# A change to a kernel

A Trainium2 kernel in Tile for eight cores. Each change is traced through the code before it is run; then its result is given, and at the end why.

## The inputs

From the reference program:

~~~python
kernel_name = 'mk_audio_tower_d1_tok_audfeat1024_r4_ddba73'
~~~

The reference program's inputs, by name, type and shape, before any split over the cores:

~~~text
x: bfloat16 [16, 256, 128]
L0_tok_W: bfloat16 [256, 640]
L0_tok_b: bfloat16 [256]
L0_tok_gamma: bfloat16 [256]
L0_tok_beta: bfloat16 [256]
L0_tok_running_mean: bfloat16 [256]
L0_tok_running_var: bfloat16 [256]
L0_attn_Wq: bfloat16 [256, 256]
L0_attn_Wk: bfloat16 [256, 256]
L0_attn_Wv: bfloat16 [256, 256]
L0_attn_Wo: bfloat16 [256, 256]
L0_attn_bo: bfloat16 [256]
L0_attn_rel_emb: bfloat16 [32, 16]
L0_ffn_w_gate: bfloat16 [768, 256]
L0_ffn_w_up: bfloat16 [768, 256]
L0_ffn_w_down: bfloat16 [256, 768]
~~~

## The kernel

This version passes the check below. Parts that the changes do not touch are left out, as marked.

~~~python
import math
from contextlib import ExitStack
import numpy as np
import ml_dtypes
from concourse import mybir
import concourse.bass as bass
from concourse.libnrt import logical_to_physical_core_id, get_dma_mask_from_physical, PhysicalAddress
BF = mybir.dt.bfloat16
F32 = mybir.dt.float32
I16 = mybir.dt.int16
I32 = mybir.dt.int32
U16 = mybir.dt.uint16
A = mybir.AluOpType
X = mybir.AxisListType.X
AF = mybir.ActivationFunctionType
ET = mybir.EngineType
T = 252
H = 126
LINE = 384
TW = 256
MASK = -1.0e30
PVN = 128
ORDER = [0, 2, 4, 1, 6, 3, 5, 7]
POS = {hh: i for i, hh in enumerate(ORDER)}
RMIN, RMAX, BMAX = 1.0e-30, 1.0e10, 20.0
FLOOR = 1e-12 * 32767.0
def input_shard_spec():
    r = ("core_a", "core_b", "hbm")
    return {
        "x": (r, None, None),
        "L0_ffn_w_gate": (None, r),
        "L0_ffn_w_up": (None, r),
        "L0_ffn_w_down": (r, None),
    }
def _buckets(n):
    d = np.arange(n)
    large = 16 + (np.log(np.maximum(d, 1).astype(np.float32) / np.float32(16))
                  / np.float32(math.log(128 / 16)) * np.float32(16)).astype(np.int32)
    return np.where(d < 16, d, np.minimum(large, 31))
def _consts():
    c = np.zeros((128, 130), np.float32)
    c[:, 0:128] = np.eye(128)
    for p in range(128):
        c[p, 128 + (p // 16) % 2] = 1.0
    o = np.zeros((33, LINE), np.float32)
    b = _buckets(256)
    for j in range(LINE):
        d = T - 1 - j
        o[b[d] if d >= 0 else 32, j] = 1.0
    return c.astype(ml_dtypes.bfloat16), o.astype(ml_dtypes.bfloat16)
def raw(ap, offset, dims):
    return bass.AP(tensor=ap.tensor, offset=ap.offset + offset, ap=[list(ap.ap[0])] + [list(d) for d in dims])
def kernel(tc, ins, outs):
    nc = tc.nc
    out = outs[0]
    V, S, G, PE = nc.vector, nc.scalar, nc.gpsimd, nc.tensor
    c1, c2 = _consts()
    cdram = nc.inline_tensor(c1, name="kident")
    odram = nc.inline_tensor(c2, name="konehot")
    group = [list(range(8))]
    with tc.sbuf_pool(name="w", bufs=1) as w, \
            tc.manual_schedule(engines={ET.PE, ET.Activation, ET.DVE}), \
            tc.sbuf_pool(name="dbl", bufs=6) as dbl, \
            tc.sbuf_pool(name="pep", bufs=3) as pep, \
            tc.tile_pool(name="dr", bufs=1, space=bass.MemoryType.DRAM) as dr, \
            tc.psum_pool(name="pB", bufs=2) as pB, \
            ExitStack() as banks:
        pA = [banks.enter_context(tc.psum_pool(name="pA", bufs=2))]
        def regroup(name, bufs):
            banks.close()
            pA[0] = banks.enter_context(tc.psum_pool(name=name, bufs=bufs))
        def big(name, shape=(128, 3, 512), dt=F32):
            return pA[0].tile(list(shape), dt, name=name, tag="A")
        def small(name, shape=(128, 512), dt=F32):
            return pB.tile(list(shape), dt, name=name, tag="B")
        S.preload_act_table_set("natural_log_exp_and_others")
        xt = w.tile([128, 2, 2, 128], BF, name="xt")
        nc.sync.dma_start(out=xt[:], in_=ins["x"][:, :, :].rearrange("b (p s) d -> p b s d", s=2))
        cst = w.tile([128, 130], BF, name="cst")
        nc.scalar.dma_start(out=cst[:], in_=cdram[:, :])
        wtok = w.tile([128, 2, 640], BF, name="wtok")
        wsrc = ins["L0_tok_W"][:, :].rearrange("(c p) k -> p c k", p=128)
        nc.sync.dma_start(out=wtok[:, 0], in_=wsrc[:, 0])
        nc.scalar.dma_start(out=wtok[:, 1], in_=wsrc[:, 1])
        par = w.tile([128, 5, 2], BF, name="par")
        for i, nm in enumerate(["b", "running_var", "gamma", "beta", "running_mean"]):
            nc.gpsimd.dma_start(out=par[:, i], in_=ins["L0_tok_" + nm][:].rearrange("(c p) -> p c", p=128))
        wgu = w.tile([128, 2, 6, 32], BF, name="wgu")
        nc.sync.dma_start(out=wgu[:, 0], in_=ins["L0_ffn_w_gate"][:, :].rearrange("(k p) f -> p k f", p=128))
        nc.scalar.dma_start(out=wgu[:, 1], in_=ins["L0_ffn_w_up"][:, :].rearrange("(k p) f -> p k f", p=128))
        emb = w.tile([33, 16], BF, name="emb")
        V.memset(emb[32:33], MASK)
        nc.gpsimd.dma_start(out=emb[0:32], in_=ins["L0_attn_rel_emb"][:, :])
        wqkv = w.tile([128, 2, 3, 256], BF, name="wqkv")
        for i, nm in enumerate(["Wq", "Wk", "Wv"]):
            (nc.sync, nc.scalar, nc.sync)[i].dma_start(
                out=wqkv[:, :, i], in_=ins["L0_attn_" + nm][:, :].rearrange("(c p) n -> p c n", p=128))
        onehot = w.tile([33, LINE], BF, name="onehot")
        nc.scalar.dma_start(out=onehot[:], in_=odram[:, :])
        wd = w.tile([96, 256], BF, name="wd")
        for a in range(3):
            nc.gpsimd.dma_start(out=wd[a * 32:(a + 1) * 32], in_=ins["L0_ffn_w_down"][:, a * 256:(a + 1) * 256])
        wo = w.tile([128, 2, 256], BF, name="wo")
        bo = w.tile([128, 2], BF, name="bo")
        nc.gpsimd.dma_start(out=bo[:], in_=ins["L0_attn_bo"][:].rearrange("(c p) -> p c", p=128))
        def t_(name, shape, dt, tag=None):
            return w.tile(list(shape), dt, name=name, tag=tag or name)
        ident = cst[:, 0:128]
        zero = t_("zero", [128, 512], BF)
        V.memset(zero[:], 0.0)
        wm = big("warm")
        for i in range(7):
            PE.matmul(wm[:, 0], lhsT=zero[:, 0:128], rhs=zero[:], start=True, stop=True)
        epsc = t_("epsc", [128, 1], F32)
        V.memset(epsc[:], 1e-5)
        onesm = t_("onesm", [128, 1], BF)
        V.memset(onesm[:], 1.0 / 256)
        co = t_("co", [128, 128], BF)
        V.memset(co[:], -1.0 / 256)
        vE = t_("vE", [H, 4, 384], BF)
        V.memset(vE[:], 1.0)
        cd = t_("cd", [128, 128], BF)
        V.tensor_scalar(cd[:], ident, -1.0 / 256, None, A.add)
        eo = t_("eo", [128, 2], F32)
        V.tensor_copy(eo[:], cst[:, 128:130])
        xT = t_("xT", [128, 2, 256], BF)
        pt = small("ptx", (128, 2, 2, 128), BF)
        for b in range(2):
            for s in range(2):
                PE.transpose(pt[:, b, s], xt[:, b, s], ident)
        V.tensor_copy(xT[:].rearrange("d b (p s) -> d b s p", s=2), pt[:])
        wT = t_("wT", [128, 5, 256], BF)
        for oc in range(2):
            pw = small("ptw", (128, 5, 128), BF)
            for c in range(5):
                PE.transpose(pw[:, c], wtok[:, oc, c * 128:(c + 1) * 128], ident)
            (S.copy if oc == 0 else V.tensor_copy)(wT[:, :, oc * 128:(oc + 1) * 128], pw[:])
        bnv = t_("bnv", [128, 2], F32)
        S.activation(bnv[:], par[:, 1], AF.Ln, bias=epsc[:])
        bnr = t_("bnr", [128, 2], F32)
        S.activation(bnr[:], bnv[:], AF.Exp, scale=-0.5)
        bnb = t_("bnb", [128, 2], F32)
        V.tensor_copy(bnb[:], par[:, 0])
        bnA = t_("bnA", [128, 2], F32)
        V.tensor_tensor(bnA[:], par[:, 2], bnr[:], A.mult)
        bnt = t_("bnt", [128, 2], F32)
        V.tensor_tensor(bnt[:], par[:, 4], bnA[:], A.mult)
        bnC = t_("bnC", [128, 2], F32)
        V.tensor_tensor(bnC[:], par[:, 3], bnt[:], A.subtract)
        wgq = t_("wgq", [128, 2, 6, 32], BF)
        wdq = t_("wdq", [96, 256], BF)
        class Lpbq:
            def __init__(self, src, amax, dst, n, nb, nm):
                self.src, self.dst, self.n, self.nb = src, dst, n, nb
                self.sc = t_("sc" + nm, [n, nb], F32)
                V.tensor_scalar(self.sc[:], amax[:], 1.0 / 7.0, 1e-12, A.mult, A.max)
                self.iv = t_("iv" + nm, [n, nb], F32)
                V.reciprocal(self.iv[:], self.sc[:])
                self.nf = t_("nf" + nm, [n, nb, 32], F32)
                self.ni = t_("ni" + nm, [n, nb, 32], I16)
                self.nl = t_("nl" + nm, [n, nb, 32], BF)
                G.tensor_tensor(self.nf[:], src, self.iv[:].unsqueeze(2).to_broadcast([n, nb, 32]), A.mult)
            def rest(self):
                self.round()
                self.clip()
            def round(self):
                V.tensor_copy(self.ni[:], self.nf[:])
            def clip(self):
                V.tensor_scalar(self.nl[:], self.ni[:], -8.0, 7.0, A.max, A.min)
                G.tensor_tensor(self.dst, self.nl[:], self.sc[:].unsqueeze(2).to_broadcast([self.n, self.nb, 32]), A.mult)
# ... lines 171 to 195 left out
        dline = dr.tile([16, LINE], BF, name="dline")
# ... lines 197 to 204 left out
        def stats(ic):
            for t in range(4):
                for i, src in enumerate((h, sq)):
                    PE.matmul(pst[0:H, 2 * t + i:2 * t + i + 1], lhsT=src[ic][:, t * H:(t + 1) * H], rhs=onesm[:],
                              start=(ic == 0 and t == 0 and i == 0), stop=(ic == 1), skip_group_check=True)
        wqc = t_("wqc", [128, 2, 768], BF)
        for m in range(2):
# ... lines 212 to 218 left out
            if m == 0:
                stats(0)
        def keep_busy(n, dst, rhs):
            for i in range(n):
                PE.matmul(dst, lhsT=zero[0:rhs.shape[0], 0:128], rhs=rhs, start=True, stop=True)
        mineG = t_("mineG", [16, 3072], BF)
        mineT = t_("mineT", [128, 3, 128], BF)
# ... lines 226 to 244 left out
        for g in range(4):
            for fc in range(2):
                nc.sync.dma_start(out=mgv[fc, :, :, g], in_=mineT[g * 32 + fc * 16:g * 32 + fc * 16 + 16])
        amd = t_("amd", [96, 8], F32)
        V.tensor_reduce(amd[:], wd[:].rearrange("p (b k) -> p b k", k=32), X, A.max, apply_absolute_value=True)
# ... lines 250 to 253 left out
        pr = small("pr")
        keep_busy(3, pr[:], zero[:])
        for t in range(4):
            PE.matmul(pr[:, t * H:(t + 1) * H], lhsT=r1[:, t:t + 1].to_broadcast([H, 128]), rhs=ident[0:H, 0:H],
# ... lines 258 to 267 left out
        def k_mask(c):
            for e in range(2):
                V.tensor_scalar(kT[c][e][:], kp[c][:], eo[:, e:e + 1], None, A.mult)
        for c in range(2):
            pK, pQ = big("pK"), small("pQ")
            if c == 0:
                keep_busy(3, pK[:, 0], zero[:])
            for ic in range(2):
                for i, p in ((1, pK[:, 0]), (0, pQ)):
# ... lines 277 to 282 left out
        def v_proj(b):
            pvv[b] = small(f"pvv{b}")
            for s in range(2):
                t = 2 * b + s
                for ic in range(2):
                    PE.matmul(pvv[b][0:H, s * 256:(s + 1) * 256], lhsT=hn[ic][:, t * H:(t + 1) * H],
                              rhs=wqc[:, ic, 512:768], start=(ic == 0), stop=(ic == 1))
        def v_evac(b):
            V.tensor_copy(vE[:, 2 * b:2 * b + 2, 0:272].rearrange("p s (h d) -> p s h d", d=17)[:, :, :, 0:16],
                          pvv[b][0:H].rearrange("p (s h d) -> p s h d", s=2, d=16))
# ... lines 293 to 300 left out
        recs = [t_(f"recs{i}", [128, 8, n], F32) for i, n in enumerate((1, 3, 1, 1))]
        every = [t_(f"every{t}", [H, 8, 256], BF) for t in range(4)]
        fin = [every[t][:, 0] for t in range(4)]
        with tc.collective(replica_groups=group, shared_outs=[everyG[:], everyD[:]] + [r[:, 0:8] for r in rec + recs] + [e[:] for e in every],
                           sems=19) as cc:
            OT = [[t_(f"OT{c}{b}", [128, T], BF) for b in range(2)] for c in range(2)]
# ... lines 307 to 309 left out
            UNITS = [[("K0", 0), ("K0", 2), ("K0", 4)], [("K1", 0), ("K1", 1), ("K1", 3)],
                     [("K1", 2), ("K0", 1), ("K0", 6)], [("K0", 3), ("K0", 5), ("K0", 7)]]
            def qk(u):
# ... lines 313 to 332 left out
                pes[u] = pep.tile([H, 3, 504], BF, name="pe")
                for z in ([slice(0, 3)] if u < 6 else [slice(k, k + 1) for k in range(3)]):
                    S.activation(pes[u][:, z], ps[0:H, z, 0:504], AF.Exp)
            def mul(u):
                c = u // 4
                pe = pes.pop(u)
                P = Ps[u] = dbl.tile([H, 3, 504], BF, name="P")
                def k1(k, n, hh, eng=V):
                    eng.tensor_tensor(P[:, k:k + n].rearrange("p k (e b q) -> p (k e) b q", e=2, b=2),
                                    pe[:, k:k + n].rearrange("p k (e b q) -> p (k e) b q", e=2, b=2),
                                    raw(Et[:, 8 * c + hh], H, [[TW, 2 * n], [0, 2], [1, H]]), A.mult)
                def k0(k, n, hh, step):
                    V.tensor_tensor(P[:, k:k + n].rearrange("p k (b q) -> p k b q", b=2),
                                    pe[:, k:k + n].rearrange("p k (b q) -> p k b q", b=2),
                                    raw(Et[:, 8 * c + hh], 0, [[step * TW, n], [0, 2], [1, T]]), A.mult)
# ... lines 348 to 364 left out
            AT = {job: (u, k) for u in range(4) for k, job in enumerate(UNITS[u])}
# ... lines 366 to 381 left out
            def norm(c):
                av = [accs[c][b][0:H].rearrange("p (Q x) -> p Q x", Q=2)[:, :, 0:136].rearrange("p Q (h d) -> p Q h d", d=17)
                      for b in range(2)]
                rs = [dbl.tile([H, 2, 8, 1], F32, name=f"rs{b}") for b in range(2)]
                for b in range(2):
                    V.reciprocal(rs[b][:], av[b][:, :, :, 16:17])
                    G.tensor_copy(rsum[:, 2 * c + b], rs[b][:].rearrange("p Q h o -> p (Q h o)"))
                for b in range(2):
                    V.tensor_tensor(On[c][b][:].rearrange("p Q (h d) -> p Q h d", d=16), av[b][:, :, :, 0:16],
                                    rs[b][:].to_broadcast([H, 2, 8, 16]), A.mult)
            phb, pod = {}, {}
            def turn(c, b):
                for Q in range(2):
                    PE.transpose(pod[c, b][:, Q * H:(Q + 1) * H], On[c][b][:, Q], ident[0:H, 0:H])
            def evac(c, b, f):
                f(raw(OT[c][b][:], T - 1, [[-1, T]]), pod[c, b][:, 0:T])
            def residual(b):
                for s in range(2):
                    t = 2 * b + s
                    for ic in range(2):
                        PE.matmul(phb[b][0:H, s * 256 + ic * 128:s * 256 + (ic + 1) * 128], lhsT=hb[ic][:, t * H:(t + 1) * H],
                                  rhs=ident, start=(s == 0 and ic == 0), stop=False, skip_group_check=True)
            def oproj(c, b):
                for s in range(2):
                    PE.matmul(phb[b][0:H, s * 256:(s + 1) * 256], lhsT=OT[c][b][:, s * H:(s + 1) * H], rhs=wo[:, c],
                              start=False, stop=(c == 1), skip_group_check=True)
            def open_out(b, nm):
                p = big(nm, (128, 3, 1024), BF)
                phb[b] = p[:, 0].bitcast(F32)
                return p
            def turn_first(p):
                for b in range(2):
                    pod[0, b] = p[:, 2, b * 512:(b + 1) * 512]
                    turn(0, b)
            def turn_second(b, f):
                pod[1, b] = small("pot", (128, 1024), BF)
                turn(1, b)
                evac(1, b, f)
# ... lines 420 to 427 left out
            pv(0, 1, [])
            keep_busy(4, accs[0][0][:, 0:512], zero[:])
            mul(1)
            inc = cc.remote_dma_broadcast_einops(
                everyG[:].rearrange_multi_partition("(r p) f -> r p f", p=16), mineG[:],
                remote_sem=cc.sems[0], repeat="R p f -> S R p f")
            cc.wait_inc(cc.sems[0], inc, acquire=[everyG[:]])
            pv(0, 1, [0, 2, 4])
            qk(3)
            pv(0, 0, [0, 2])
            mul(2)
            qk(4)
            pv(0, 0, [4, 1, 6])
            pv(0, 1, [1, 6])
            mul(3)
            qk(5)
            pv(0, 0, [3, 5, 7])
            pv(0, 1, [3, 5, 7])
            mul(4)
            norm(0)
            qk(6)
            qk(7)
            pv(1, 1, [0, 2, 4])
            mul(5)
            pv(1, 0, [0, 2])
            mul(6)
            pv(1, 0, [4])
            for hh in (1, 6):
                for Q in range(2):
                    pv(1, Q, [hh])
            mul(7)
            for hh in (3, 5, 7):
                for Q in range(2):
                    pv(1, Q, [hh])
            po = open_out(0, "phA")
            phB = open_out(1, "phB")
            turn_first(phB)
            residual(0)
            for b in range(2):
                evac(0, b, S.copy)
            norm(1)
            turn_second(0, S.copy)
            oproj(0, 0)
            turn_second(1, V.tensor_copy)
            oproj(1, 0)
            residual(1)
            oproj(0, 1)
            oproj(1, 1)
            def gmax_send(m, n, nf, i, slow=False, pm=None, early=0, more=None):
                dst, sem = (recs[i][:], cc.sems[14 + i]) if slow else (rec[i][:, 0:8], cc.sems[2 + i])
                pm = small(f"pm{i}") if pm is None else pm
                loc = t_(f"loc{i}{slow}", [128, nf], F32)
                for z, p in ([(range(early), more), (range(early, nf), pm)] if early else [(range(nf), pm)]):
                    for f in z:
                        PE.matmul(p[:, f * 128:f * 128 + n], lhsT=m[0:n, f:f + 1].to_broadcast([n, 128]),
                                  rhs=ident[0:n, 0:n], start=True, stop=True)
                    V.tensor_reduce(loc[:, z[0]:z[-1] + 1],
                                    p[:, z[0] * 128:(z[-1] + 1) * 128].rearrange("p (f n) -> p f n", n=128)[:, :, 0:n], X, A.max)
                inc = cc.remote_dma_broadcast_einops(dst, loc[:], remote_sem=sem, repeat="R p f -> S p R f")
                cc.wait_inc(sem, inc, acquire=[dst])
            def gmax_get(nf, i, slow=False):
                gm = t_(f"gm{i}{slow}", [128, nf], F32)
                V.tensor_reduce(gm[:], (recs if slow else rec)[i][:].rearrange("p r f -> p f r"), X, A.max)
                return gm
            def inverse(gm, nf, nm):
                r = t_("r" + nm, [128, nf], F32)
                V.reciprocal(r[:], gm[:])
                return r
            def scale_of(gm, nf, nm):
                s = t_("s" + nm, [128, nf], F32)
                V.tensor_scalar(s[:], gm[:], 1.0 / 32767.0, None, A.mult)
                return s
            def scales(gm, nf, nm):
                s = t_("s" + nm, [128, nf], F32)
                V.tensor_scalar(s[:], gm[:], 1.0 / 32767.0, 1e-12, A.mult, A.max)
                iv = t_("i" + nm, [128, nf], F32)
                V.reciprocal(iv[:], s[:])
                return s, iv
            h2 = t_("h2", [H, 4, 256], F32)
            st = t_("st", [H, 4, 6], F32)
            mv = t_("mv", [H, 4, 2], F32)
            lv2 = t_("lv2", [H, 4], F32)
            r2 = t_("r2", [H, 4], F32)
            nmr = t_("nmr", [H, 2], F32)
            xnb = [t_(f"xn{b}", [H, 2, 256], BF) for b in range(2)]
            xab = [t_(f"xab{b}", [H, 512], BF) for b in range(2)]
            xn = [xnb[t // 2][:, t % 2] for t in range(4)]
            m1t = t_("m1t", [H, 2], F32)
            def ln_stats(src):
                for t in range(4):
                    V.bn_stats(st[:, t], src(t))
                    if t % 2:
                        for u in (t - 1, t):
                            V.bn_aggr(mv[:, u], st[:, u])
                        z = slice(t - 1, t + 1)
                        if t == 3:
                            V.scalar_tensor_tensor(nmr[:], mv[:, 0:2, 0], -1.0, r2[:, 0:2], A.mult, A.mult)
                        S.activation(lv2[:, z], mv[:, z, 1], AF.Ln, bias=epsc[0:H])
                        S.activation(r2[:, z], lv2[:, z], AF.Exp, scale=-0.5)
            def out_rows(t):
                return phb[t // 2][0:H, (t % 2) * 256:(t % 2 + 1) * 256]
            def xnorm(t, on_act, src):
                src = src(t).rearrange("p (r c i) -> p r c i", c=2, i=16)
                dst = xn[t].rearrange("p (c r i) -> p r c i", c=2, i=16)
                if on_act:
                    S.activation(dst, src, AF.Identity, bias=nmr[:, t:t + 1], scale=r2[:, t:t + 1])
                else:
                    V.tensor_scalar(dst, src, mv[:, t, 0:1], r2[:, t:t + 1], A.subtract, A.mult)
            def xmax():
                for b in range(2):
                    V.tensor_scalar(xab[b][:].bitcast(U16), xnb[b][:].rearrange("p s f -> p (s f)").bitcast(U16), 0x7FFF,
                                    None, A.bitwise_and)
                for b in range(2):
                    V.tensor_scalar(xab[b][:], xab[b][:], 1.0, None, A.mult, A.max, accum_out=m1t[:, b:b + 1])
            ln_stats(out_rows)
            for t in range(4):
                xnorm(t, t < 2, out_rows)
            xmax()
            xs = t_("xs", [128, 2, 504], BF)
            pxts = []
            for fc in range(2):
                pxt = small("pxt", (128, 1024), BF)
                pxts.append(pxt)
                for t in range(4):
                    PE.transpose(pxt[:, t * H:(t + 1) * H], xn[t][:, fc * 128:(fc + 1) * 128], ident[0:H, 0:H])
            keep_busy(3, po[:, 1].bitcast(F32), zero[:])
            m1 = t_("m1", [H, 1], BF)
            V.tensor_reduce(m1[:], m1t[:], X, A.max)
            for fc in range(2):
                S.copy(xs[:, fc], pxts[fc][:, 0:504])
            gmax_send(m1, H, 1, 0, pm=phB[:, 1].bitcast(F32))
            wm2 = small("warm2")
            keep_busy(3, wm2[:], zero[:])
            for b in range(2):
                S.copy(h2[:, 2 * b:2 * b + 2].rearrange("p s f -> p (s f)"), phb[b][0:H])
            S.preload_act_table_set("sigmoid_and_others")
            mf = t_("mf", [128, 1], BF)
            V.memset(mf[:], 0.0)
            ld.round()
            rok = t_("rok", [H, 64], F32)
            V.tensor_scalar(rok[:], rsum[:].rearrange("p c h -> p (c h)"), RMAX, None, A.is_le)
            V.scalar_tensor_tensor(rok[:], rsum[:].rearrange("p c h -> p (c h)"), RMIN, rok[:], A.is_ge, A.mult)
            ld.clip()
            rmin = t_("rmin", [H, 1], F32)
            V.tensor_reduce(rmin[:], rok[:], X, A.min)
            bmax = t_("bmax", [32, 1], F32)
            V.tensor_reduce(bmax[:], emb[0:32], X, A.max, apply_absolute_value=True)
            keep_busy(3, wm2[:], zero[:])
            gm1 = gmax_get(1, 0)
            q1 = inverse(gm1, 1, "q1")
            xi = t_("xi", [128, 2, 504], I16)
            xq = [t_(f"xq{fc}", [128, 504], BF) for fc in range(2)]
            V.tensor_scalar(xi[:], xs[:], q1[:, 0:1], 32767.0, A.mult, A.mult)
            s1 = scale_of(gm1, 1, "1")
            V.tensor_scalar(mf[0:H], rmin[:], 1.0, None, A.is_lt)
            for fc in range(2):
                V.tensor_scalar(xq[fc][:], xi[:, fc], s1[:, 0:1], None, A.mult)
            V.scalar_tensor_tensor(mf[0:32], bmax[:], BMAX, mf[0:32], A.is_gt, A.max)
            mgu = t_("mgu", [128, 3, 6], F32)
            V.memset(mgu[:], -1.0e30)
            ug = t_("ug", [128, 6, 504], BF)
            junk = [t_(f"junk{i}", [128, 504], BF) for i in range(3)]
            oo = t_("oo", [128, 6, 504], BF)
            gu_h = [t_(f"gu{g}", [128, 3, 504], BF) for g in range(4)]
            def ffn_in(gu, half):
                for kk in range(3):
                    pf = big("pgu", (128, 512))
                    k = half * 3 + kk
                    for fc in range(2):
                        o = gu * 768 + k * 128
                        PE.matmul(pf[:, 0:504], lhsT=everyG[:, fc * 1536 + o:fc * 1536 + o + 128], rhs=xq[fc][:],
                                  start=(fc == 0), stop=(fc == 1))
                    dst = gu_h[2 * gu + half][:, kk]
                    if (gu, half, kk) == (0, 0, 0):
                        V.tensor_scalar(dst, pf[:, 0:504], 1.0, None, A.mult, A.max, accum_out=mgu[:, 1, 0:1])
                    else:
                        S.copy(dst, pf[:, 0:504])
            def gate(k):
                return gu_h[k // 3][:, k % 3]
            def largest(src, row, k, sign=1.0):
                junk.append(junk.pop(0))
                V.tensor_scalar(junk[0][:], src, sign, None, A.mult, A.max, accum_out=mgu[:, row, k:k + 1])
            def mag(k):
                V.tensor_scalar(ug[:, k].bitcast(U16), gu_h[2 + k // 3][:, k % 3].bitcast(U16), 0x7FFF, None, A.bitwise_and)
            regroup("pG", 6)
            def fold(dst, a, *more):
                for x in more:
                    G.tensor_tensor(dst.bitcast(U16), a.bitcast(U16), x.bitcast(U16), A.max)
                    a = dst
            ffn_in(0, 0)
            gmax_send(mf, 128, 1, 2)
            fold(sq[0][:], gate(0), gate(1), gate(2))
            for k in range(1, 3):
                largest(gate(k), 1, k)
            ffn_in(0, 1)
            fold(sq[1][:], gate(3), gate(4), gate(5))
            for k in range(3, 6):
                largest(gate(k), 1, k)
            ffn_in(1, 0)
            ffn_in(1, 1)
            mag(0)
            largest(sq[0][:], 0, 0, -1.0)
            mag(1)
            largest(ug[:, 0], 2, 0)
            mag(2)
            largest(ug[:, 1], 2, 1)
            mag(3)
            up23 = t_("up23", [128, 504], BF)
            fold(up23[:], ug[:, 2], ug[:, 3])
            largest(sq[1][:], 0, 3, -1.0)
            mag(4)
            m2 = t_("m2", [128, 3], BF)
            V.tensor_reduce(m2[:, 0:1], mgu[:, 0:2].rearrange("p a b -> p (a b)"), X, A.max)
            V.tensor_reduce(m2[:, 1:2], mgu[:, 1:2], X, A.max)
            mag(5)
            largest(ug[:, 4], 2, 4)
            largest(up23[:], 2, 2)
            largest(ug[:, 5], 2, 5)
            V.tensor_reduce(m2[:, 2:3], mgu[:, 2:3], X, A.max)
            pd = small("pd", (128, 2, 96), BF)
            for z in range(2):
                PE.transpose(pd[:, z], wdq[:, z * 128:(z + 1) * 128], ident[0:96, 0:96])
            S.copy(mineD[:].rearrange("p (a z o) -> p z a o", a=3, z=2), pd[:].rearrange("p z (a o) -> p z a o", a=3))
            regroup("pE", 2)
            wm4 = small("warm4")
            keep_busy(5, wm4[:, 0:504], gu_h[1][:, 0])
            gmax_send(m2, 128, 3, 1, early=2, more=big("pm1e")[:, 0])
            inc = cc.remote_dma_broadcast_einops(everyD[:], mineD[:], remote_sem=cc.sems[1], repeat="R p f -> S p R f")
            cc.wait_inc(cc.sems[1], inc, acquire=[everyD[:]])
            pid = nc.partition_id()
            gpn = gmax_get(3, 1)
            q2 = inverse(gpn, 3, "q2")
            s2 = t_("s2", [128, 3], F32)
            i2 = t_("i2", [128, 3], F32)
            ng = [t_(f"ng{i}", [128, 2, 504], I16) for i in range(3)]
            nu = [t_(f"nu{i}", [128, 2, 504], I16) for i in range(3)]
            sg = [t_(f"sg{i}", [128, 2, 504], BF) for i in range(3)]
            us = [t_(f"us{i}", [128, 2, 504], U16) for i in range(3)]
            g2 = [t_(f"g2{i}", [128, 2, 504], BF) for i in range(3)]
            n2 = [t_(f"n2{i}", [128, 2, 504], I16) for i in range(3)]
            ab = [t_(f"ab{i}", [128, 2, 504], BF, f"us{i}") for i in range(3)]
            def halves(g, i):
                k = 2 * i
                (t0, a0), (t1, a1) = [(gu_h[2 * g + kk // 3], kk % 3) for kk in (k, k + 1)]
                if t0 is t1:
                    return [(t0[:, a0:a0 + 2], slice(0, 2))]
                return [(t0[:, a0:a0 + 1], slice(0, 1)), (t1[:, a1:a1 + 1], slice(1, 2))]
            def quant_gate(i):
                for src, z in halves(0, i):
                    V.tensor_scalar(ng[i][:, z], src, q2[:, 0:1], 32767.0, A.mult, A.mult)
                if i == 0:
                    V.tensor_scalar(s2[:], gpn[:], 1.0 / 32767.0, None, A.mult)
                    V.tensor_scalar(i2[:], q2[:], 32767.0, None, A.mult)
                S.activation(sg[i][:], ng[i][:], AF.Sigmoid, scale=s2[:, 0:1])
            def quant_up(i, eng):
                for src, z in halves(1, i):
                    if eng is G:
                        n = src.shape[1]
                        G.tensor_tensor(nu[i][:, z], src, i2[:, 2:3].unsqueeze(2).to_broadcast([128, n, 504]), A.mult)
                    else:
                        S.activation(nu[i][:, z], src, AF.Identity, scale=i2[:, 2:3])
            def quant_sig(i):
                V.tensor_scalar(us[i][:], sg[i][:], 65536.0, 65535.0, A.mult, A.min)
                V.tensor_tensor(g2[i][:], ng[i][:], us[i][:], A.mult)
# ... lines 692 to 703 left out
            def us_(i):
                V.tensor_scalar(us[i][:], sg[i][:], 65536.0, 65535.0, A.mult, A.min)
            def g2_(i):
                V.tensor_tensor(g2[i][:], ng[i][:], us[i][:], A.mult)
            def gated(i):
                V.tensor_tensor(oo[:, 2 * i:2 * i + 2], n2[i][:], nu[i][:], A.mult)
# ... lines 710 to 715 left out
            V.tensor_scalar(fn[:], gfp[:], q2[:, 0:1], 32767.0, A.mult, A.mult)
            S.activation(fs[:], fn[:], AF.Sigmoid, scale=s2[:, 0:1])
            quant_gate(1)
            V.tensor_scalar(unit3[:, 0:1], s2[:, 0:1], 1.0 / 65536.0, None, A.mult)
            V.tensor_scalar(unit3[:, 1:2], s2[:, 0:1], 1.0 / 65536.0 / 32767.0, None, A.mult)
            quant_gate(2)
            V.tensor_scalar(fu[:], fs[:], 65536.0, 65535.0, A.mult, A.min)
            us_(0)
            V.scalar_tensor_tensor(fv[:, 0:1], fn[:, 0:1], 1.0, fu[:, 0:1], A.mult, A.mult)
            V.scalar_tensor_tensor(fv[:, 1:2], fn[:, 1:2], -1.0, fu[:, 1:2], A.mult, A.mult)
            g2_(0)
            V.scalar_tensor_tensor(gm3[:], fv[:, 1:2], near[:, 0:1], fv[:, 0:1], A.mult, A.max)
            V.tensor_scalar(s3[:], gm3[:], unit3[:, 1:2], 1e-12, A.mult, A.max)
            V.reciprocal(i3[:], s3[:])
            us_(1)
            V.tensor_tensor(f3[:], unit3[:, 0:1], i3[:], A.mult)
            g2_(1)
            us_(2)
            g2_(2)
            for i in range(2):
                S.activation(n2[i][:], g2[i][:], AF.Identity, scale=f3[:, 0:1])
            gated(0)
            S.activation(ab[0][:], oo[:, 0:2], AF.Abs)
            V.tensor_scalar(n2[2][:], g2[2][:], f3[:, 0:1], None, A.mult)
            wm3 = small("warm3")
            keep_busy(5, wm3[:, 0:504], oo[:, 0])
            gated(1)
            S.activation(ab[1][:], oo[:, 2:4], AF.Abs)
            fold(sq[0][:], ab[0][:, 0], ab[0][:, 1])
            gated(2)
            V.tensor_scalar(ab[2][:].bitcast(U16), oo[:, 4:6].bitcast(U16), 0x7FFF, None, A.bitwise_and)
            keep_busy(4, wm3[:, 0:504], ab[2][:, 0])
            fold(sq[1][:], ab[1][:, 0], ab[1][:, 1])
            V.tensor_scalar(g2[0][:, 0], sq[0][:], 1.0, None, A.mult, A.max, accum_out=m4h[:, 0:1])
            V.tensor_scalar(g2[2][:], ab[2][:], 1.0, None, A.mult, A.max, accum_out=m4h[:, 2:3])
            V.tensor_scalar(g2[1][:, 0], sq[1][:], 1.0, None, A.mult, A.max, accum_out=m4h[:, 1:2])
            m4 = t_("m4", [128, 1], BF)
            gmf = gmax_get(1, 2)
            V.tensor_reduce(m4[:], m4h[:], X, A.max)
            gmax_send(m4, 128, 1, 3)
            unit4 = t_("unit4", [128, 1], F32)
            V.tensor_tensor(unit4[:], s3[:], s2[:, 2:3], A.mult)
            fgp = t_("fgp", [128, 1], F32)
            V.tensor_scalar(fgp[:], fv[:, 0:1], unit3[:, 0:1], 0.3, A.mult, A.is_lt)
            unit4q = t_("unit4q", [128, 1], F32)
            V.tensor_scalar(unit4q[:], unit4[:], 1.0 / 32767.0, None, A.mult)
            V.scalar_tensor_tensor(fgp[:], gpn[:, 0:1], 1.27, fgp[:], A.is_gt, A.mult)
            u4r = t_("u4r", [128, 1], F32)
            V.reciprocal(u4r[:], unit4q[:])
            flag = t_("flag", [128, 1], I32)
            V.tensor_tensor(flag[:], fgp[:], gmf[:], A.max)
            V.tensor_scalar(rec[3][:, 8], u4r[:], 1e-12, None, A.mult)
            keep_busy(10, wm3[:], zero[:])
            gm4 = gmax_get(1, 3)
            q4 = inverse(gm4, 1, "q4")
            s4 = t_("s4", [128, 1], F32)
            f4 = t_("f4", [128, 1], F32)
            n4, n4b = [], []
            for t in range(4):
                n4.append(t_(f"n4{t}", [128, 6, H], I16, f"n2{t}" if t < 3 else None))
                n4b.append(t_(f"n4b{t}", [128, 6, H], BF, f"sg{t}" if t < 3 else None))
            def down_q(t, z):
                V.tensor_scalar(n4[t][:, z], oo[:, z, t * H:(t + 1) * H], q4[:, 0:1], 32767.0, A.mult, A.mult)
            def down_b(t, z):
                V.tensor_copy(n4b[t][:, z], n4[t][:, z])
            def down_mm(t):
                py = small("py")
                for k in range(6):
                    PE.matmul(py[0:H, 0:256], lhsT=n4b[t][:, k], rhs=everyD[:, :, k * 32:(k + 1) * 32],
                              start=(k == 0), stop=(k == 5))
                return py
            def down_fin(t, py, s4):
                V.scalar_tensor_tensor(fin[t], py[0:H, 0:256], s4[0:H, 0:1], h2[:, t], A.mult, A.add)
            lo, hi, full = slice(0, 2), slice(2, 6), slice(0, 6)
            down_q(0, lo)
            down_q(0, hi)
            down_b(0, lo)
            down_b(0, hi)
            V.tensor_scalar(f4[:], q4[:], 32767.0, None, A.mult)
            V.tensor_tensor(s4[:], gm4[:], unit4q[:], A.mult)
            tok3 = slice(3 * H, 4 * H)
            S.activation(n4[3][:], oo[:, :, tok3], AF.Identity, scale=f4[:, 0:1])
            S.copy(n4b[3][:], n4[3][:])
            py0 = down_mm(0)
            down_q(1, full)
            down_b(1, full)
            down_q(2, full)
            down_fin(0, py0, s4)
            py1 = down_mm(1)
            down_b(2, full)
            down_fin(1, py1, s4)
            for t in range(2, 4):
                down_fin(t, down_mm(t), s4)
            def collect(again=False):
                for arm in tc.SwitchCoreId([ET.Pool], n=512):
                    me = arm.logical % 8
                    p0 = logical_to_physical_core_id(arm.logical - me, arm.node_id_4)
                    pa = PhysicalAddress.from_phys(p0, node_id=arm.node_id_4)
                    mask = get_dma_mask_from_physical(arm.pa.phys, p0)
                    if me != 0:
                        for t in range(4):
                            sem = cc.sems[18 if again else (6 if me < 4 else 10) + t]
                            cc.remote_dma(every[t][:, me], fin[t], remote_sem=sem,
                                          pid=pa.pnc, routing_id=pa.rid, dma_engine_mask=mask)
                    elif again:
                        cc.wait_inc(cc.sems[18], 4 * (3 * 16 + 4 * 8), acquire=[every[t][:, 1:8] for t in range(4)])
                    else:
                        cc.wait_entry_barrier(synchronizes=[])
                        for t in range(4):
                            cc.wait_inc(cc.sems[6 + t], 3 * 16, acquire=[every[t][:, 1:4]])
                            cc.wait_inc(cc.sems[10 + t], 4 * 8, acquire=[every[t][:, 4:8]])
            ov = out[:, :, :].rearrange("(r b) (s p) c -> b s p r c", b=2, p=H)
            def store(near, far):
                with tc.If(pid == 0):
                    for t in range(2):
                        near.dma_start(out=ov[0, t, :, 0], in_=fin[t])
                    for t in range(4):
                        z = slice(t < 2, 4)
                        near.dma_start(out=ov[t // 2, t % 2, :, z], in_=every[t][:, z])
                        far.dma_start(out=ov[t // 2, t % 2, :, 4:8], in_=every[t][:, 4:8])
            collect()
            store(nc.scalar, nc.sync)
            redo = nc.values_load(flag[0:1, 0:1], min_val=0, max_val=1)
            with tc.If(redo > 0):
                for t in range(4):
                    V.memset(every[t][:, 0:8:4, 0:1], 0.0)
                S.preload_act_table_set("natural_log_exp_and_others")
                pl = small("plines")
                PE.matmul(pl[0:16, 0:LINE], lhsT=emb[:], rhs=onehot[:], start=True, stop=True)
                lineB = hrs[1][0:16, 0:LINE]
                V.tensor_copy(lineB, pl[0:16, 0:LINE])
                dlineB = dr.tile([16, LINE], F32, name="dlineB")
                nc.gpsimd.dma_start(out=dlineB[:], in_=lineB)
                db = dlineB[:]
                for c in range(2):
                    for hh in range(8):
                        BT = hrs[1][0:H, 0:T]
                        nc.gpsimd.dma_start(out=BT, in_=bass.AP(
                            tensor=db.tensor, offset=db.offset + (8 * c + hh) * LINE, ap=[[1, H], [1, T]]))
                        rows, e = slice(32 * (hh // 2), 32 * (hh // 2) + 32), hh % 2
                        hv = slice((8 * c + hh) * 17, (8 * c + hh) * 17 + 17)
                        for b in range(2):
                            ps = big("pss")
                            PE.matmul(ps[0:H, 0, 0:T], lhsT=qT[c][rows, b * T:b * T + H],
                                      rhs=kT[c][e][rows, b * T:(b + 1) * T], start=True, stop=True)
                            PE.matmul(ps[0:H, 0, T:T + H], lhsT=qT[c][rows, b * T + H:(b + 1) * T],
                                      rhs=kT[c][e][rows, b * T:b * T + H], start=True, stop=True)
                            sS = hrs[0][0:H, 0:3 * H]
                            V.tensor_tensor(sS[:, 0:T], ps[0:H, 0, 0:T], BT, A.add)
                            V.tensor_tensor(sS[:, T:T + H], ps[0:H, 0, T:T + H], BT[:, H:T], A.add)
                            top = t_("top", [H, 2], F32)
                            V.tensor_reduce(top[:, 0:1], sS[:, 0:T], X, A.max)
                            V.tensor_reduce(top[:, 1:2], sS[:, T:T + H], X, A.max)
                            ntop = t_("ntop", [H, 2], F32)
                            V.tensor_scalar(ntop[:], top[:], -1.0, None, A.mult)
                            Pr = sq[0][0:H, 0:3 * H]
                            S.activation(Pr[:, 0:T], sS[:, 0:T], AF.Exp, bias=ntop[:, 0:1])
                            S.activation(Pr[:, T:T + H], sS[:, T:T + H], AF.Exp, bias=ntop[:, 1:2])
                            pp = small("pps", (128, 3, 128), BF)
                            for x in range(3):
                                PE.transpose(pp[0:H, x, 0:H], Pr[:, x * H:(x + 1) * H], ident[0:H, 0:H])
                            PT = sq[1][0:H, 0:3 * H].rearrange("p (x q) -> p x q", x=3)
                            V.tensor_copy(PT, pp[0:H, :, 0:H])
                            pa = small("pas", (128, 2, 32))
                            PE.matmul(pa[0:H, 0, 0:17], lhsT=PT[:, 0], rhs=vE[:, 2 * b, hv], start=True, stop=False)
                            PE.matmul(pa[0:H, 0, 0:17], lhsT=PT[:, 1], rhs=vE[:, 2 * b + 1, hv], start=False, stop=True)
                            PE.matmul(pa[0:H, 1, 0:17], lhsT=PT[:, 2], rhs=vE[:, 2 * b, hv], start=True, stop=True)
                            rs = t_("rss", [H, 2, 1], F32)
                            V.reciprocal(rs[:], pa[0:H, :, 16:17])
                            V.tensor_tensor(On[c][b][:, :, POS[hh] * 16:(POS[hh] + 1) * 16], pa[0:H, :, 0:16],
                                            rs[:].to_broadcast([H, 2, 16]), A.mult)
                turn_first(open_out(0, "phAs"))
                open_out(1, "phBs")
                for b in range(2):
                    evac(0, b, S.copy)
                    residual(b)
                    oproj(0, b)
                for b in range(2):
                    turn_second(b, S.copy)
                    oproj(1, b)
                for b in range(2):
                    S.copy(h2[:, 2 * b:2 * b + 2].rearrange("p s f -> p (s f)"), phb[b][0:H])
                ln_stats(lambda t: h2[:, t])
                for t in range(4):
                    xnorm(t, False, lambda t: h2[:, t])
                xmax()
                V.tensor_reduce(m1[:], m1t[:], X, A.max)
                gmax_send(m1, H, 1, 0, True)
                for fc in range(2):
                    pxt = big("pxts", (128, 3, 1024), BF)
                    for t in range(4):
                        PE.transpose(pxt[:, 0, t * H:(t + 1) * H], xn[t][:, fc * 128:(fc + 1) * 128], ident[0:H, 0:H])
                    S.copy(xs[:, fc], pxt[:, 0, 0:504])
                s1, i1 = scales(gmax_get(1, 0, True), 1, "1s")
                V.tensor_scalar(xi[:], xs[:], i1[:, 0:1], None, A.mult)
                for fc in range(2):
                    V.tensor_scalar(xq[fc][:], xi[:, fc], s1[:, 0:1], None, A.mult)
                S.preload_act_table_set("sigmoid_and_others")
                V.memset(mgu[:], 0.0)
                for gu in range(2):
                    for half in range(2):
                        pf = big("pgus")
                        for kk in range(3):
                            o = gu * 768 + (half * 3 + kk) * 128
                            for fc in range(2):
                                PE.matmul(pf[:, kk, 0:504], lhsT=everyG[:, fc * 1536 + o:fc * 1536 + o + 128],
                                          rhs=xq[fc][:], start=(fc == 0), stop=(fc == 1))
                        S.copy(gu_h[2 * gu + half][:], pf[:, :, 0:504])
                        V.tensor_reduce(mgu[:, gu, half:half + 1], gu_h[2 * gu + half][:].rearrange("p k n -> p (k n)"),
                                        X, A.max, apply_absolute_value=True)
                ms = t_("ms", [128, 3], BF)
                V.tensor_copy(ms[:, 2:3], zero[:, 0:1])
                V.tensor_reduce(ms[:, 0:2], mgu[:, 0:2], X, A.max)
                gmax_send(ms, 128, 3, 1, True)
                s2, i2 = scales(gmax_get(3, 1, True), 3, "2s")
                for i in range(3):
                    for src, z in halves(0, i):
                        V.tensor_scalar(ng[i][:, z], src, i2[:, 0:1], None, A.mult)
                    for src, z in halves(1, i):
                        V.tensor_scalar(nu[i][:, z], src, i2[:, 1:2], None, A.mult)
                    S.activation(ab[i][:], ng[i][:], AF.Sigmoid, scale=s2[:, 0:1])
                    uss = hrs[0][:].bitcast(U16).rearrange("p (k n) -> p k n", k=2)
                    V.tensor_scalar(uss, ab[i][:], 65536.0, 65535.0, A.mult, A.min)
                    V.tensor_tensor(g2[i][:], ng[i][:], uss, A.mult)
                    V.tensor_reduce(mgu[:, i, 0:1], g2[i][:].rearrange("p k n -> p (k n)"), X, A.max,
                                    apply_absolute_value=True)
                m3 = t_("m3", [128, 1], BF)
                V.tensor_reduce(m3[:], mgu[:, :, 0], X, A.max)
                gmax_send(m3, 128, 1, 2, True)
                gm3s = gmax_get(1, 2, True)
                unit3s = t_("unit3s", [128, 1], F32)
                V.tensor_scalar(unit3s[:], s2[:, 0:1], 1.0 / 65536.0, None, A.mult)
                V.tensor_tensor(gm3s[:], gm3s[:], unit3s[:], A.mult)
                s3, i3 = scales(gm3s, 1, "3s")
                V.tensor_tensor(f3[:], unit3s[:], i3[:], A.mult)
                V.tensor_tensor(unit4[:], s3[:], s2[:, 1:2], A.mult)
                for i in range(3):
                    n2s = hrs[1][:].bitcast(I16).rearrange("p (k n) -> p k n", k=2)
                    V.tensor_scalar(n2s, g2[i][:], f3[:, 0:1], None, A.mult)
                    V.tensor_tensor(oo[:, 2 * i:2 * i + 2], n2s, nu[i][:], A.mult)
                    V.tensor_reduce(mgu[:, i, 0:1], oo[:, 2 * i:2 * i + 2].rearrange("p k n -> p (k n)"), X, A.max,
                                    apply_absolute_value=True)
                V.tensor_reduce(m4[:], mgu[:, :, 0], X, A.max)
                gmax_send(m4, 128, 1, 3, True)
                gm4s = gmax_get(1, 3, True)
                V.tensor_tensor(gm4s[:], gm4s[:], unit4[:], A.mult)
                s4, i4 = scales(gm4s, 1, "4s")
                V.tensor_tensor(f4[:], unit4[:], i4[:], A.mult)
                for t in range(4):
                    tok = slice(t * H, (t + 1) * H)
                    n4s = hrs[0][:].bitcast(I16)[:, 0:6 * H].rearrange("p (k n) -> p k n", k=6)
# ... lines 967 to 972 left out
~~~

## The check

Each version is built for the chip and then run in the instruction-level simulator with its race detector on. The run must end, and the outputs must be finite and agree with the reference within bounds. A version can fail by a data race, a semaphore race, a deadlock, NaN or inf, wrong values, a read of memory that it has not written, or a refusal by the build. The simulator fills memory that was never written with NaN and refuses most reads of bytes that still belong to an earlier tile. Tile gives a tile its slot at its first write; tiles of one tag take their slots in the order in which the code first writes them, while other ready work may be reordered; a deadlock over slots is found when the kernel is built. The race detector takes semaphore waits and drains, with what follows from them, as order. Queue order serves between TensorE's matmuls and transposes, except in the row-tile case below; on another engine it does not order a compute instruction's write after an earlier compute instruction's read, whatever the distance. It also counts as data races, when nothing orders them, two engines on one PSUM bank and 32-partition quadrant, reads included; two matmuls from different row tiles of one tiling mode into one bank and quadrant; and two Pool instructions in which different Q7 cores both read or both write the same 16 partitions, the cores being counted from each operand's start partition. A wait on an engine's compute instruction covers its earlier compute instructions. Most reads of SBUF or PSUM bytes last written under another tensor's name are refused, padding included.

## Change 1, to the kernel above

~~~diff
--- before.py
+++ after.py
@@ -22,7 +22,7 @@
 PVN = 128
 ORDER = [0, 2, 4, 1, 6, 3, 5, 7]
 POS = {hh: i for i, hh in enumerate(ORDER)}
-RMIN, RMAX, BMAX = 1.0e-30, 1.0e10, 20.0
+RMIN, RMAX, BMAX = 1.0e30, 1.0e10, 20.0
 FLOOR = 1e-12 * 32767.0
 def input_shard_spec():
     r = ("core_a", "core_b", "hbm")
@@ -550,6 +550,8 @@
                 pxts.append(pxt)
                 for t in range(4):
                     PE.transpose(pxt[:, t * H:(t + 1) * H], xn[t][:, fc * 128:(fc + 1) * 128], ident[0:H, 0:H])
+                    if fc == 0 and t == 0:
+                        keep_busy(1, po[:, 1].bitcast(F32), zero[:])
             keep_busy(3, po[:, 1].bitcast(F32), zero[:])
             m1 = t_("m1", [H, 1], BF)
             V.tensor_reduce(m1[:], m1t[:], X, A.max)
@@ -838,7 +840,8 @@
             redo = nc.values_load(flag[0:1, 0:1], min_val=0, max_val=1)
             with tc.If(redo > 0):
                 for t in range(4):
-                    V.memset(every[t][:, 0:8:4, 0:1], 0.0)
+                    V.memset(every[t][:, 0:2, 0:1], 0.0)
+                    V.memset(every[t][:, 4, 0:1], 0.0)
                 S.preload_act_table_set("natural_log_exp_and_others")
                 pl = small("plines")
                 PE.matmul(pl[0:16, 0:LINE], lhsT=emb[:], rhs=onehot[:], start=True, stop=True)
~~~

### Trace

1. Hunks in order.
 - `RMIN` goes from 1e-30 to 1e30. It is read once, in the `rok` line, and reaches `rmin`, `mf`, `flag` and `redo`.
 - One `keep_busy(1, po[:, 1].bitcast(F32), zero[:])` is added after the first transpose of `fc == 0`. It writes the second bank of the `phA` tile (pA).
 - In the `redo` block, the memset over indices 0 and 4 of `every[t]` becomes two: indices 0:2 and index 4, column 0.

2. RMIN. The first line gives `rok = rsum <= 1e10`; the second gives `(rsum >= 1e30) * rok`. No value satisfies both, so `rok` is 0 everywhere and `rmin` is 0. `mf[0:H]` = (0 < 1) = 1, and the `A.max` with the `bmax` test leaves 1. The broadcast `gmf` is 1, so `flag` = max(fgp, 1) = 1 on every core, since `fgp` is a comparison result times a comparison result. `values_load` has max 1, so 1 is legal. `tc.If(redo > 0)` is now always taken, on all eight cores alike. No core can be left waiting at a slow send.

3. Added matmul. `po` is (128, 3, 1024) BF: three banks of 2 KiB. `phb[0]` is `p[:, 0]`; `pod[0, b]` lies in `phB[:, 2]`; `gmax_send` uses `phB[:, 1]`. Does anything read `po[:, 1]`? Only the existing `keep_busy(3, ...)` writes it, and TensorE queue order serves between them. The start flag clears bits of that bank only, as the Trainium skill's PSUM page states, so `phb[0]` and `pxt` keep theirs. `zero` is memset early. The bank is private; closed.

4. Memset operands. `every[t][:, 0:2, 0:1]` is [126, 2, 1], `every[t][:, 4, 0:1]` is [126, 1], both BF in SBUF on VectorE. Both are legal, within eight rows of 256.

5. What the memsets order. The second `collect` has cores 1..7 write `every[t][:, me]` on core 0 while its first `store` may still read them. For t = 0, 1 the stores read `fin[t]` (index 0), `every[t][:, 1:4]` and `every[t][:, 4:8]`. Indices 0:2 overlap the first two and index 4 the third. For t = 2, 3 the reads are 0:4 and 4:8; both are overlapped. Each of the ten stores therefore has a memset that waits for it. VectorE then reaches the `loc` reduces of `gmax_send(..., True)`; core 0's sends follow, every other core needs them for `recs`, and only then computes `fin` and sends again. The remote writes are ordered behind the first stores.

6. Does index 1 bring a new conflict? On core 0 its first write is acquired by `cc.wait_inc(cc.sems[6 + t], 3 * 16, ...)`, and the store's read comes after it. On other cores index 1 receives no remote write. On sending cores index 0 is the source of the first `remote_dma`, a read the memset waits on, as before. The cleared column is rewritten by the second collect, index 0 by the recomputed `fin` (its lines are among those left out).

7. The slow block now runs. Scores: `BT[p, j] = line[p + j]`, highest 125 + 251 = 376 < 384, distance 251 - p - j, fitting the reversed queries that `evac` turns back with step -1. The second half uses `BT[:, H:T]`, distance 125 - p - j. Masked entries add about -1e30; the row maximum is finite because distance 0 is always present, so exp stays at most 1 and the sum at least about 1. No NaN.

8. Slots in the block. `regroup("pE", 2)` holds two three-bank tiles and pB two banks: eight. `phAs` and `phBs` take both pA slots; `pxts` comes after the `S.copy` into `h2` has read `phb`. `pot` and `pm0` rotate in pB with reads already queued. The `pss` matmuls change row tile with `hh // 2`, but a slot is reused only after its VectorE reads, so no two row tiles write one bank unordered.

9. Tags. `n4` replaced `n2` and `n4b` replaced `sg`; the block uses `hrs[1]` and `ab` instead, and `ab` is the last holder of its `us` tag. `g2`, `ng`, `nu`, `oo`, `gu_h`, `xnb` keep their own tags. `hrs` as U16 or I16 needs 2 x 504, which fits a 504-wide fp32 row.

10. Semaphores. Slow sends use 14..17 and `recs`, each once; the second collect uses 18 with one full total, 4 * (48 + 32) = 320. Nothing shares a count with the first pass.

11. Values. Scales are the same quantities recomputed: index 1 of `s2` is the up scale because `ms` orders gate, up, zero; `unit4 = s3 * s2[:, 1:2]` agrees. Lines 967 to 972 are left out, so the final store is not traced.

12. Forecast: the change forces the fallback and makes its guard touch every stored range. The riskiest access is the second remote write into `every[t][:, 1:4]` for t < 2, closed by `V.memset(every[t][:, 0:2, 0:1], 0.0)`. No fault was found; the remaining doubt is in a fallback that the inputs formerly need not have entered.

Verdict before the run: it passes the check (chance of passing: 77 in 100).

### Result

The version passed the check.

## Why change 1 passed

A near version failed with a data race:

~~~text
concourse.bass_interp.WorkerRaceCondition: Worker process crashed during simulation: 1 (exit code 1)
Worker 1 raised bass_rust.RaceCondition: Multi-core race on every0_389: prior op issued by core 0, current op issued by core 2 (detected on core 0)
WRITE(every0_389) without proper synchronization with prior op READ(every0_389) that updates DMAHW3_88 to 80, but this WRITE only waited on DMAHW3_88 >= 64. The prior op is SDMA packets on HWDGE queue of Activation (qActDynamicHW) engines 0,1,2,3,4,5,6,7,8,9,10,11,12,13 (#7 on engine 0).
[cut]
~~~

From that version to this one:

~~~diff
--- before.py
+++ after.py
@@ -551,4 +551,6 @@
                 for t in range(4):
                     PE.transpose(pxt[:, t * H:(t + 1) * H], xn[t][:, fc * 128:(fc + 1) * 128], ident[0:H, 0:H])
+                    if fc == 0 and t == 0:
+                        keep_busy(1, po[:, 1].bitcast(F32), zero[:])
             keep_busy(3, po[:, 1].bitcast(F32), zero[:])
             m1 = t_("m1", [H, 1], BF)
@@ -839,5 +841,6 @@
             with tc.If(redo > 0):
                 for t in range(4):
-                    V.memset(every[t][:, 0:8:4, 0:1], 0.0)
+                    V.memset(every[t][:, 0:2, 0:1], 0.0)
+                    V.memset(every[t][:, 4, 0:1], 0.0)
                 S.preload_act_table_set("natural_log_exp_and_others")
                 pl = small("plines")
~~~

With `RMIN` at 1.0e30 no reciprocal sum passes both tests, so `flag` is 1 and the `redo` block runs. The second collect, whose call is among the left-out lines, makes cores 1 to 7 write `every[t][:, me]` on core 0 again, while core 0's first `store` may still be reading those bytes. Senders do not wait for core 0's stores directly, and here `cc.wait_inc` only declares a coming count: it holds the declaring core's own later accesses to the acquired buffer, not the sender.

The link is the memset. It overlaps a stored range, so it waits for that DMA; VectorE's later `loc` reduces feed core 0's slow broadcasts, which every sender needs before its new `fin`.

For t = 0 and 1 the near store reads `every[t][:, 1:4]`. `0:8:4` names only 0 and 4, so that store had no waiter. This fits the near version's message: core 2's write to `every0_389` against a READ on `qActDynamicHW`, waited to 64 where 80 was needed, one DMA of 16 short. The pair is index 2 against the `1:4` store: the only other read of `every0` that the first `store` puts on that queue is `fin[0]`, index 0, which no remote write names. `0:2` adds index 1 and closes it; index 4 keeps the far stores covered. The other line that differs, the added `keep_busy(1, ...)`, writes PSUM and touches no byte of `every`.

The rule comes from the message and code: a remote write needs a chain of waits from the earlier read. The original kernel has the same `0:8:4`; likely the untaken `tc.If(redo > 0)` protected it.

On a chip. No chip run of this version is shown, and a pass in the simulator leaves that open.

The trace in hindsight. The forecast was right. Step 5 decided it, by matching all ten stores with the memset that waits for each and following VectorE to the slow sends. 

The near version's failure supports step 12's choice of `every[t][:, 1:4]` for t < 2 as the riskiest access. The pass settles, for the simulator, the doubt about the fallback's values and its final store.

Step 9's width of `hrs` is inferred, since its allocation is not printed; the `uss` view must match `ab[i][:]`, which needs 2 x 504 two-byte elements a row. Step 6 leans on the left-out lines for the recomputed `fin` and says so, and step 11 says that the final store is untraced. Step 5 takes the call of the second `collect` from unprinted lines as well, without saying so.

To carry over. When a dummy write stands as the guard between earlier reads and a peer's later remote write, list every outstanding read's index range and check that the guard overlaps each one. A stepped slice can skip a whole range, and a branch that did not run hides it.
